# A change to a kernel

A Trainium2 kernel in raw Bass. Each change is traced through the code before it is run; then its result is given, and at the end why.

## The inputs

From the reference program:

~~~python
kernel_name = 'mk_prb_d1_jaxref_r8_a50ee6'
~~~

The reference program's inputs, by name, type and shape:

~~~text
L0_attn_x: float32 [4, 512, 128]
L0_attn_ln1_g: float32 [128]
L0_attn_ln1_b: float32 [128]
L0_attn_ln2_g: float32 [128]
L0_attn_ln2_b: float32 [128]
L0_attn_W_qkv: float32 [128, 384]
L0_attn_W_O: float32 [128, 128]
L0_attn_b_O: float32 [128]
L0_attn_W_ug: float32 [128, 256]
L0_attn_b_ug: float32 [256]
L0_attn_B_w: float32 [128, 128]
L0_attn_A: float32 [128]
L0_attn_C_w: float32 [128, 128]
L0_attn_mlp_W1: float32 [128, 512]
L0_attn_mlp_b1: float32 [512]
L0_attn_mlp_W2: float32 [512, 128]
L0_attn_mlp_b2: float32 [128]
L0_ffn_router_ln_w: float32 [128]
L0_ffn_router_ln_b: float32 [128]
L0_ffn_router_w: float32 [128, 8]
L0_ffn_router_b: float32 [8]
L0_ffn_exp_ln_w: float32 [8, 128]
L0_ffn_exp_ln_b: float32 [8, 128]
L0_ffn_w1: float32 [8, 128, 512]
L0_ffn_b1: float32 [8, 512]
L0_ffn_w2: float32 [8, 512, 128]
L0_ffn_b2: float32 [8, 128]
L0_ffn_out_ln_w: float32 [128]
L0_ffn_out_ln_b: float32 [128]
~~~

## The kernel

This version passes the check below. Parts that the changes do not touch are left out, as marked.

~~~python
from contextlib import ExitStack
import numpy as np
import concourse.bass as bass
from concourse import mybir
ALU = mybir.AluOpType
ACT = mybir.ActivationFunctionType
F32 = mybir.dt.float32
BF16 = mybir.dt.bfloat16
I32 = mybir.dt.int32
U32 = mybir.dt.uint32
AX_X = mybir.AxisListType.X
P = 128
D = 128
NB, SEQ = 4, 512
T = NB * SEQ // P
TB = SEQ // P
H, DH = 16, 8
HG = 4
W = 32
NBLK = SEQ // W
NCH = NBLK // 2
E, FF, K = 8, 512, 2
FC = FF // P
NT = (NB * SEQ * K) // P + E - 1
MB = NB * SEQ // P
EPS = 1e-5
NEG = -1e30
C_ID = 0
C_TRI = C_ID + P
C_HEAD = C_TRI + P
C_BLK = C_HEAD + H
C_MASK = C_BLK + W
C_RESET = C_MASK + 4 * W
C_IE = C_RESET + E * T
C_J = C_IE + E
C_TI = C_J + MB
C_SEL = C_TI + NT
C_ONE = C_SEL + 1
C_ID0 = C_ONE + E
C_PAD = C_ID0 + K * T
C_N = C_PAD + NT
V_G1, V_B1, V_G2, V_B2, V_BU, V_A, V_RW, V_RB = range(8)
V_M1 = 8
V_N = V_M1 + FC
K_W1 = 0
K_W2 = K_W1 + FF
K_EW = K_W2 + FC * D
K_EB = K_EW + 1
K_B1 = K_EB + 1
K_B2 = K_B1 + FC
K_N = K_B2 + D
R_G, R_O, R_M2, R_OB = 0, D, 2 * D, 3 * D
R_N = 4 * D
QR = 32
RP = 3 * QR
RING = 6
STEPS = 12
LEAD = 10
DR = D + 1
MAGIC = 0x5F3759DF
def constants():
    c = np.zeros((P, C_N), np.float32)
    p = np.arange(P)
    c[:, C_ID:C_ID + P] = np.eye(P)
    c[:, C_TRI:C_TRI + P] = p[:, None] < p[None, :]
    c[:, C_HEAD:C_HEAD + H] = p[:, None] // DH == np.arange(H)[None, :]
    c[:, C_BLK:C_BLK + W] = p[:, None] // W == np.arange(W)[None, :] // DH
    q, k = p[:, None] % W, np.arange(2 * W)[None, :]
    band = (k > q) & (k <= q + W)
    c[:, C_MASK:C_MASK + 2 * W] = np.where(band & (k >= W), 0.0, NEG)
    c[:, C_MASK + 2 * W:C_MASK + 4 * W] = np.where(band, 0.0, NEG)
    c[:, C_RESET:C_RESET + E * T] = np.arange(E * T)[None, :] % T != 0
    c[:, C_IE:C_IE + E] = np.arange(E)
    c[:, C_J:C_J + MB] = np.arange(MB) * P
    c[:, C_TI:C_TI + NT] = np.arange(NT)
    c[:, C_ONE:C_ONE + E] = 1.0
    c[:, C_SEL] = p % QR == 0
    for n in range(K * T):
        c[:, C_ID0 + n] = n * P + p
    for n in range(NT):
        c[:, C_PAD + n] = (K * T + n) * P + p
    return c
def program(nc, x_d, const_d, vec_d, row_d, wqkv_d, wo_d, wug_d, bw_d, cw_d, m1_d, m2_d,
            rw_d, rb_d, pk_d, ow_d, out_d):
    xs_d = nc.dram_tensor("sorted_rows", (NT * P, DR), F32).ap()
    es_d = nc.dram_tensor("expert_rows", ((K * T + NT) * P, D), F32).ap()
    mm = nc.tensor.matmul
    ctx = ExitStack()
    with ctx:
        def sb(name, shape, dt=F32):
            return ctx.enter_context(nc.sbuf_tensor(name, shape, dt))
        def bank(name):
            return ctx.enter_context(nc.psum_tensor(name, [P, 512], F32))
        def sem(name):
            return ctx.enter_context(nc.semaphore(name))
# ... lines 96 to 108 left out
        ow = sb("ow", [P, D])
# ... lines 110 to 114 left out
        half = sb("half", [P, T // 2])
# ... lines 116 to 118 left out
        xrow = sb("xrow", [P, T, DR])
        xhat = xrow[:, :, 0:D]
        xn1T = sb("xn1T", [P, T * P])
        acc = xhat
# ... lines 123 to 125 left out
        gw = sb("gw", [P, 4, T])
# ... lines 127 to 159 left out
        ET = E * T
# ... lines 161 to 166 left out
        slotf = early[:, 9 * ET:11 * ET].rearrange("p (k e t) -> p k e t", k=K, e=E)
        logitq = vT[:, :]
        cmpj = early[:, 11 * ET:11 * ET + E * MB].rearrange("p (e j) -> p e j", e=E)
        xg = sb("xg", [P, RING, DR])
        ids = sb("ids", [P, RING], I32)
        pk = sb("pk", [P, RING * K_N])
        xeT = sb("xeT", [P, 2, P])
        heT = sb("heT", [P, 2, FF])
        eo = sb("eo", [P, RING, D])
        rowsk = pk[:, 0:K * T * D].rearrange("p (k t d) -> p k t d", k=K, t=T)
        comb = sb("comb", [P, T, D])
        padding = pk[:, 0:NT * DR].rearrange("p (n d) -> p n d", d=DR)
        st3 = sb("st3", [P, T // 2, 6])
        ln3 = sb("ln3", [P, 4, T // 2])
        rstd3 = sb("rstd3", [P, T])
        nmr3 = sb("nmr3", [P, T // 2])
        GA, GB, GC = bank("GA"), bank("GB"), bank("GC")
        S = [bank("S0"), bank("S1")]
        OV, XT, EO = bank("OV"), bank("XT"), bank("EO")
        XT4 = [GA, GB, S[0], S[1]]
        x_in = [sem(f"x_in{b}") for b in range(NB)]
        w_in = sem("w_in")
        wm_in = sem("wm_in")
        wo_in = sem("wo_in")
        xs_zero = sem("xs_zero")
        zero_set = sem("zero_set")
        rw_set = sem("rw_set")
        pool_ids = sem("pool_ids")
        xy_ready = sem("xy_ready")
        row_ids = sem("row_ids")
        scattered = [sem("scattered0"), sem("scattered1")]
        row_in = [sem(f"row_in{n}") for n in range(RING)]
        pk_in = [sem(f"pk_in{n}") for n in range(RING)]
        row_out = [sem(f"row_out{n}") for n in range(RING)]
        gathered = [sem(f"gathered{b}") for b in range(NB)]
        texp_ready = sem("texp_ready")
        stored = sem("stored")
        pool_const = sem("pool_const")
        xa_ready = sem("xa_ready")
        dve = sem("dve_chain")
        comb_chain = sem("comb_chain")
        pool_setup = sem("pool_setup")
        xh_ready = sem("xh_ready")
        pe_xT = sem("pe_xT")
        act_xT = sem("act_xT")
        act_xn = sem("act_xn")
        nmr_ready = sem("nmr_ready")
        norm1 = sem("norm1")
        act_weigh = sem("act_weigh")
        act_warm = sem("act_warm")
        act_norm3 = sem("act_norm3")
        nmr3_ready = sem("nmr3_ready")
        pool_w3 = sem("pool_w3")
        gates = sem("gates")
        logit_read = sem("logit_read")
        pe_logit = sem("pe_logit")
        diff_ready = sem("diff_ready")
        diff_exp = sem("diff_exp")
        picks_ready = sem("picks_ready")
        pe_rank = sem("pe_rank")
        slots_ready = sem("slots_ready")
        pe_q, pe_k, pe_drive, pe_v, pe_gate = sem("pe_q"), sem("pe_k"), sem("pe_drive"), sem("pe_v"), sem("pe_gate")
        pe_scores, pe_pv, pe_den, pe_y, pe_attn = sem("pe_scores"), sem("pe_pv"), sem("pe_den"), sem("pe_y"), sem("pe_attn")
        pe_hT, pe_mlp1, pe_mlp2 = sem("pe_hT"), sem("pe_mlp1"), sem("pe_mlp2")
        act_q, act_k, act_kx, act_drive, act_gate = sem("act_q"), sem("act_k"), sem("act_kx"), sem("act_drive"), sem("act_gate")
        act_exp, act_y, act_hT, act_gelu = sem("act_exp"), sem("act_y"), sem("act_hT"), sem("act_gelu")
        dve_kx, dve_vx, dve_scan, dve_max = sem("dve_kx"), sem("dve_vx"), sem("dve_scan"), sem("dve_max")
        dve_sub, dve_pT, dve_rden, dve_oT = sem("dve_sub"), sem("dve_pT"), sem("dve_rden"), sem("dve_oT")
        dve_attn, dve_h, dve_acc = sem("dve_attn"), sem("dve_h"), sem("dve_acc")
        var_ready, rstd_ready = sem("var_ready"), sem("rstd_ready")
        pe_xeT, act_xeT, pe_he, act_he, pe_eo, dve_eo = (
            sem("pe_xeT"), sem("act_xeT"), sem("pe_he"), sem("act_he"), sem("pe_eo"), sem("dve_eo"))
        var3_ready, rstd3_ready, out_ready = sem("var3_ready"), sem("rstd3_ready"), sem("out_ready")
        out0_ready = sem("out0_ready")
        block = ctx.enter_context(nc.Block())
        def tok3(ap):
            return ap.rearrange("p (t d) -> p t d", d=D)
        def chain(eng, count):
            def link(ins):
                count[0] += 1
                ins.then_inc(dve, 1)
                eng.wait_ge(dve, count[0])
            return link
        def after(t, k):
            return t[0], t[1] + k
        def tile(t):
            return t[0] * RING + t[1]
        def turn_of(t):
            return t[0] + t[1] // RING
        def exists(t):
            return not isinstance(t[0], int) or 0 <= tile(t) < NT
        def need(eng, semaphore, value):
            if not isinstance(value, int) or value > 0:
                eng.wait_ge(semaphore, value)
        def spread(b):
            heads = [(m, g) for m in range(4) for g in range(HG)]
            n = 6 if isinstance(b, int) and b == 0 else 10
            return heads[:n], heads[n:]
        def sequences(eng, attend, step, start=lambda n: None, end=lambda n: None, unroll=False):
            first = LEAD - 2
            drain = NT - first - (NB - 2) * STEPS
            def lead(n):
                start(n)
                late = n - (STEPS - 2)
                if late >= 0:
                    for s in range(late, late + 1 if n < STEPS - 1 else LEAD):
                        step((0, s - 2))
            attend(0, lead)
            if unroll:
                for b in range(1, NB - 1):
                    attend(b, lambda n: step((0, (b - 1) * STEPS + first + n)))
            else:
                with eng.Fori(1, NB - 1) as b:
                    attend(b, lambda n: step(((b - 1) * (STEPS // RING), first + n)))
            def last(n):
                if n < drain:
                    step((0, NT - drain + n))
                end(n)
            attend(NB - 1, last)
        @block.sync
        def _(sp):
            for b in range(NB):
                sp.dma_start(x[:, b * TB:(b + 1) * TB, :], x_d[b].rearrange("(t p) d -> p t d", p=P)
                             ).then_inc(x_in[b], 16)
            for dst, src in ((const[:, :], const_d), (vec[:, :], vec_d), (rw[:, 0:E], rw_d),
                             (rb[:, :], rb_d.unsqueeze(0).to_broadcast([P, E]))):
                sp.dma_start(dst, src).then_inc(w_in, 16)
            for dst, src in ((wqkv[:, :], wqkv_d), (wug[:, :], wug_d), (bw[:, :], bw_d), (rowf, row_d)):
                sp.dma_start(dst, src).then_inc(wm_in, 16)
            for dst, src in ((wo[:, :], wo_d), (cw[:, :], cw_d), (m1[:, :], m1_d),
                             (m2[:, :, :], m2_d.rearrange("(c p) d -> p c d", p=P)),
                             (ow[:, :], ow_d.unsqueeze(0).to_broadcast([P, D]))):
                sp.dma_start(dst, src).then_inc(wo_in, 16)
            sp.wait_ge(zero_set, 2)
            sp.dma_start(xs_d.rearrange("(n p) d -> p n d", p=P), padding).then_inc(xs_zero, 16)
            def load_packet(t):
                u = t[1] % RING
                need(sp, dve_eo, tile(t) - RING + 1)
                e = sp.value_load(texp[0:1, bass.ds(tile(t), 1)], min_val=0, max_val=E - 1)
                sp.dma_start(pk[:, u * K_N:(u + 1) * K_N], pk_d[bass.ds(e, 1)].rearrange("a p n -> p (a n)")
                             ).then_inc(pk_in[u], 16)
            def load_rows(t):
                u = t[1] % RING
                need(sp, pe_xeT, tile(t) - RING + 1)
                need(sp, pool_ids, tile(t) - RING + 1)
                sp.dma_start(xg[:, u, :], xs_d[bass.ds(tile(t) * P, P), :]).then_inc(row_in[u], 16)
            sp.wait_ge(xs_zero, 16)
            sp.wait_ge(texp_ready, 1)
            for n in range(RING):
                load_packet((0, n))
            for h in range(2):
                sp.wait_ge(scattered[h], 16 * K * T // 2)
            for n in range(RING):
                load_rows((0, n))
            quads = (NT - RING) // RING
            with sp.Fori(0, quads) as j:
                for u in range(RING):
                    load_rows((j, u + RING))
                    load_packet((j, u + RING))
            for n in range((quads + 1) * RING, NT):
                load_rows((0, n))
                load_packet((0, n))
            for u in range(RING):
                sp.wait_ge(row_out[u], 16 * ((NT - 1 - u) // RING + 1))
            for b in range(NB):
                for k in range(K):
                    sp.dma_start(rowsk[:, k, b * TB:(b + 1) * TB, :],
                                 es_d[bass.ds((k * T + b * TB) * P, TB * P), :].rearrange(
                                     "(t p) d -> p t d", p=P)).then_inc(gathered[b], 16)
            def put(tiles):
                sp.dma_start(out_d.rearrange("b (t p) d -> p (b t) d", p=P)[:, tiles, :], comb[:, tiles, :]
                             ).then_inc(stored, 16)
            for b in range(2, NB):
                sp.wait_ge(out_ready, b - 1)
                put(slice(b * TB, b * TB + TB))
            sp.wait_ge(out0_ready, 1)
            put(slice(0, T // 2))
            sp.wait_ge(stored, 16 * (NB - 1))
        @block.gpsimd
        def _(pool):
            pool.memset(rw[:, E:W], 0.0).then_inc(rw_set, 1)
            pool.memset(half[:, :], -0.5).then_inc(pool_const, 1)
            pool.memset(ones[:, :], 1.0).then_inc(pool_const, 1)
            pool.memset(kx[:, :, :, 0:W], 0.0).then_inc(pool_const, 1)
# ... lines 351 to 353 left out
            pool.tensor_copy(padding[:, :, D:DR].rearrange("p n d -> p (n d)").bitcast(I32),
                             const[:, C_PAD:C_PAD + NT]).then_inc(zero_set, 1)
            pool.wait_ge(wm_in, 64)
            pool.tensor_tensor(wdrive[:, :], bw[:, :], wug[:, 0:D], ALU.add).then_inc(pool_setup, 1)
# ... lines 358 to 368 left out
            pool.wait_ge(pool_setup, 7)
            pool.tensor_tensor(rowf, rowf, rowp[:, :], ALU.subtract).then_inc(pool_setup, 1)
            pool.wait_ge(pool_setup, 8)
            pool.tensor_copy(rowp[QR:2 * QR, :], rowf[QR:2 * QR]).then_inc(pool_setup, 1)
# ... lines 373 to 380 left out
            def norm2(b):
                pool.wait_ge(var_ready, b + 1)
                pool.tensor_tensor(ln2[:, 4, :], ln2[:, 3, :], half[:, 0:TB], ALU.pow).then_inc(rstd_ready, 1)
            def add_y(b):
                pool.wait_ge(act_y, b + 2)
                pool.wait_ge(norm1, 3)
                need(pool, rstd_ready, b)
                pool.tensor_tensor(xy[:, :], yS[:, :], xn[:, b * TB:(b + 1) * TB, :].rearrange("p t d -> p (t d)"),
                                   ALU.add).then_inc(xy_ready, 1)
            for k in range(K):
                for h in range(2):
# ... lines 392 to 398 left out
                    if k == 0 and h == 0:
                        pool.wait_ge(slots_ready, 1)
                        pool.wait_ge(xs_zero, 16)
                        pool.wait_ge(xh_ready, NB)
                    for t in range(first, first + T // 2):
                        if k == 1 and t == T - 2:
                            norm2(0)
                        pool.indirect_dma_start(xs_d, bass.IndirectOffsetOnAxis(ap=sloti[:, k, t:t + 1], axis=0),
                                                xrow[:, t, :], None).then_inc(scattered[h], 16)
            def attend(b, beside):
                for n in range(4):
                    beside(n)
                if b:
                    add_y(b)
                for n in range(4, 6):
                    beside(n)
                if b:
                    norm2(b)
                for n in range(6, STEPS):
                    beside(n)
            def take_ids(t):
                u = t[1] % RING
                pool.wait_ge(row_in[u], 16 * turn_of(t) + 16)
                need(pool, row_out[u], 16 * turn_of(t))
                pool.tensor_copy(ids[:, u:u + 1], xg[:, u, D:DR].bitcast(I32)).then_inc(pool_ids, 1)
            def scatter(t):
                u = t[1] % RING
                pool.wait_ge(dve_eo, tile(t) + 1)
                pool.wait_ge(pool_ids, tile(t) + 1)
                pool.indirect_dma_start(es_d, bass.IndirectOffsetOnAxis(ap=ids[:, u:u + 1], axis=0),
                                        eo[:, u, :], None).then_inc(row_out[u], 16)
            def step(t):
                for part, k in ((take_ids, 2), (scatter, 0)):
                    if exists(after(t, k)):
                        part(after(t, k))
            sequences(pool, attend, step, unroll=True)
            def norm3(h):
                pool.wait_ge(var3_ready, h + 1)
                pool.tensor_tensor(rstd3[:, h * T // 2:(h + 1) * T // 2], ln3[:, 3, :], half[:, :], ALU.pow
                                   ).then_inc(rstd3_ready, 1)
            norm3(0)
            pool.wait_ge(rstd3_ready, 1)
            pool.tensor_tensor(nmr3[:, :], ln3[:, 0, :], rstd3[:, 0:T // 2], ALU.mult).then_inc(nmr3_ready, 1)
            norm3(1)
            pool.wait_ge(act_norm3, 1)
            pool.tensor_tensor(comb[:, 0:T // 2, :], comb[:, 0:T // 2, :],
                               ow[:, :].unsqueeze(1).to_broadcast([P, T // 2, D]), ALU.mult).then_inc(pool_w3, 1)
        @block.scalar
        def _(act):
            def norm(tiles):
                for t in tiles:
                    ins = act.activation(xn[:, t, :], x[:, t, :], ACT.Identity, scale=lnt[:, 5, t:t + 1],
                                         bias=lnt[:, 10, t:t + 1])
                ins.then_inc(norm1, 1)
            act.wait_ge(nmr_ready, 1)
            norm(range(T // 4))
            act.wait_ge(w_in, 64)
            def first_norm(b):
                act.activation(xa[:, :] if b == 0 else xn1T[:, b * SEQ:(b + 1) * SEQ], XT4[b][:, :], ACT.Identity,
                               scale=vec[:, V_G1:V_G1 + 1], bias=vec[:, V_B1:V_B1 + 1]
                               ).then_inc(xa_ready if b == 0 else act_xn, 1)
            for b in range(NB):
                act.wait_ge(pe_xT, b + 1)
                if b >= 2:
                    act.wait_ge(pe_logit, b - 1)
                act.activation(xrT[:, b % 2, :], XT4[b][:, :], ACT.Identity,
                               scale=vec[:, V_RW:V_RW + 1], bias=vec[:, V_RB:V_RB + 1]).then_inc(act_xT, 1)
                if b == 0:
                    first_norm(0)
# ... lines 468 to 470 left out
            def start(n):
                if n == 4:
                    norm(range(T // 2, T))
                if n == 1:
                    act.wait_ge(diff_ready, 1)
                    act.activation(gw[:, 2, :], gw[:, 3, :], ACT.Exp).then_inc(diff_exp, 1)
            def warm(function, n):
                need(act, act_warm, n)
                act.activation(spare[:, :], const[:, C_ONE:C_ONE + 1], function).then_inc(act_warm, 1)
            act.sem_inc(act_gelu, FC)
            act.sem_inc(act_y, 1)
            act.wait_ge(pool_const, 3)
            def attend(b, beside):
                act.wait_ge(pe_q, b + 1)
                act.activation(qT[:, :], GA[:, :], ACT.Identity, scale=float(DH) ** -0.5).then_inc(act_q, 1)
                act.wait_ge(pe_k, b + 1)
                act.wait_ge(dve_kx, b + 1)
                need(act, act_kx, b)
                act.activation(kT[:, :], GB[:, :], ACT.Identity).then_inc(act_k, 1)
                beside(0)
                act.wait_ge(pe_drive, b + 1)
                act.wait_ge(dve_scan, b + 1)
                act.activation(drive[:, :], GC[:, :], ACT.Identity, bias=vec[:, V_BU:V_BU + 1]).then_inc(act_drive, 1)
                act.wait_ge(act_k, b + 1)
                act.wait_ge(pe_scores, NCH * b + NCH)
                mine = spread(b)[1]
                for i, (m, g) in enumerate(mine):
                    ins = act.activation(kx[:, m, g, W:], kT[:, :], ACT.Identity,
                                         scale=const[:, C_HEAD + 4 * g + m:C_HEAD + 4 * g + m + 1])
                    if i == len(mine) - 3:
                        beside(1)
                ins.then_inc(act_kx, 1)
                act.wait_ge(pe_gate, b + 2)
                act.activation(gate[:, :], GB[:, :], ACT.Tanh, scale=0.5).then_inc(act_gate, 1)
                beside(2)
                beside(3)
                warm(ACT.Exp, 2 * b)
                for c in range(NCH):
                    act.wait_ge(dve_sub, NCH * b + c + 3)
                    act.wait_ge(dve_pT, NCH * b + c + 1)
                    act.activation(pr[:, c % 2, :], sc[:, c % 2, :], ACT.Exp).then_inc(act_exp, 1)
                act.wait_ge(pe_y, b + 1)
                act.activation(yS[:, :], GA[:, :], ACT.Identity).then_inc(act_y, 1)
                warm(ACT.Gelu, 2 * b + 1)
                for n in range(4, 9):
                    beside(n)
                act.wait_ge(pe_hT, b + 1)
                act.activation(hT[:, :], GB[:, :], ACT.Identity, scale=vec[:, V_G2:V_G2 + 1],
                               bias=vec[:, V_B2:V_B2 + 1]).then_inc(act_hT, 1)
                beside(9)
                act.wait_ge(pe_mlp2, b + 1)
                for c in range(FC):
                    act.wait_ge(pe_mlp1, FC * b + c + 1)
                    act.activation(gT[:, c, :], [GA, GB, GC, GA][c][:, :], ACT.Gelu,
                                   bias=vec[:, V_M1 + c:V_M1 + c + 1]).then_inc(act_gelu, 1)
                for n in range(10, STEPS):
                    beside(n)
            def gelu(t):
                u, i = t[1] % 2, tile(t)
                act.wait_ge(pe_he, i + 1)
                need(act, pe_eo, i - 1)
                b1 = (t[1] % RING) * K_N + K_B1
                for c in range(FC):
                    ins = act.activation(heT[:, u, c * P:(c + 1) * P], S[u][:, c * P:(c + 1) * P], ACT.Gelu,
                                         bias=pk[:, b1 + c:b1 + c + 1])
                ins.then_inc(act_he, 1)
            def rows_T(t):
                i, u, w = tile(t), t[1] % 2, (t[1] % RING) * K_N
                act.wait_ge(pe_xeT, i + 1)
                act.wait_ge(pk_in[t[1] % RING], 16 * turn_of(t) + 16)
                need(act, pe_he, i - 1)
                act.activation(xeT[:, u, :], XT[:, 0:P], ACT.Identity, scale=pk[:, w + K_EW:w + K_EW + 1],
                               bias=pk[:, w + K_EB:w + K_EB + 1]).then_inc(act_xeT, 1)
            def step(t):
                for part, k in ((rows_T, 2), (gelu, 1)):
                    if exists(after(t, k)):
                        part(after(t, k))
            sequences(act, attend, step, start=start)
            act.wait_ge(gates, 3)
            for b in range(NB // 2, NB):
                act.wait_ge(gathered[b], 16 * K)
                for t in range(b * TB, (b + 1) * TB):
                    act.activation(comb[:, t, :], rowsk[:, 0, t, :], ACT.Identity, scale=gw[:, 0, t:t + 1])
                    ins = act.activation(rowsk[:, 1, t, :], rowsk[:, 1, t, :], ACT.Identity, scale=gw[:, 1, t:t + 1])
            ins.then_inc(act_weigh, 1)
            act.wait_ge(nmr3_ready, 1)
            for t in range(T // 2):
                ins = act.activation(comb[:, t, :], comb[:, t, :], ACT.Identity, scale=rstd3[:, t:t + 1],
                                     bias=nmr3[:, t:t + 1])
            ins.then_inc(act_norm3, 1)
        @block.tensor
        def _(pe):
            pe.wait_ge(w_in, 64)
            pe.wait_ge(rw_set, 1)
            def turn(b):
                pe.wait_ge(xh_ready, b + 1)
                for t in range(TB):
                    last = nc.tensor.transpose(XT4[b][:, t * P:(t + 1) * P],
                                               xhat[:, b * TB + t, :], ident)
                last.then_inc(pe_xT, 1)
            def route(b):
                pe.wait_ge(act_xT, b + 1)
                for q in range(4):
                    last = mm(GC[q * W:(q + 1) * W, b * P:(b + 1) * P], rw[:, :],
                              xrT[:, b % 2, :].rearrange("p (t q j) -> p t q j", q=4, j=W)[:, :, q, :],
                              start=True, stop=True)
                last.then_inc(pe_logit, 1)
# ... lines 578 to 582 left out
            def start(n):
                if n == 0:
                    pe.wait_ge(picks_ready, 1)
                    pe.wait_ge(pool_const, 3)
                    mm(XT[:, 0:ET], const[:, C_TRI:C_TRI + P], picks, start=True, stop=True)
                    mm(EO[:, 0:ET], ones[:, :], picks, start=True, stop=True).then_inc(pe_rank, 1)
# ... lines 589 to 595 left out
            def bias_row(out, at):
                mm(out, sel0[:, :], rowp[:, at:at + D].unsqueeze(1).to_broadcast([RP, TB, D]),
                   start=True, stop=False, skip_group_check=True)
            def sums(out, h):
                q, k = slice(h * SEQ // 2, (h + 1) * SEQ // 2), slice(h * NBLK // 2, (h + 1) * NBLK // 2)
                for s in range(2):
                    for g in range(HG):
                        last = mm(out[g * W:(g + 1) * W, q], const[:, C_BLK:C_BLK + W], pT[:, k, g, s, :],
                                  start=(s == 0), stop=(s == 1), skip_group_check=True)
                last.then_inc(pe_den, 1)
            def per_tile(out, lhs, rhs, h=None):
                for t in range(TB) if h is None else range(h * TB // 2, (h + 1) * TB // 2):
                    last = mm(out[:, t * P:(t + 1) * P], lhs[:, t * P:(t + 1) * P], rhs, start=False,
                              stop=(t == TB - 1), skip_group_check=True)
                return last
            def pv(kb, first):
                n = 2 if kb + 1 < NBLK else 1
                lo = pT[:, kb, 0, 1, :]
                for g in range(HG):
                    rhs = bass.AP(lo.tensor, lo.offset + g * 2 * W, [list(lo.ap[0]), [HG * 2 * W - W, n], [1, W]])
                    last = mm(OV[g * W:(g + 1) * W, kb * W:(kb + n) * W], vx[:, kb, g * W:(g + 1) * W], rhs,
                              start=first, stop=(kb == NBLK - 1), skip_group_check=True)
                return last
            def attend(b, beside):
# ... lines 620 to 624 left out
                mm(GC[:, :], wdrive[:, :], xa[:, :], start=True, stop=True).then_inc(pe_drive, 1)
                pe.wait_ge(act_q, b + 1)
                mm(GA[:, :], wv[:, :], xa[:, :], start=True, stop=True).then_inc(pe_v, 1)
                pe.wait_ge(act_k, b + 1)
                pe.wait_ge(pool_setup, 12)
                bias_row(GB[:, :], R_G)
                per_tile(GB, xa, wug[:, D:2 * D]).then_inc(pe_gate, 1)
                for n in range(1, 4):
                    beside(n)
                pe.wait_ge(dve_kx, b + 2)
                pe.wait_ge(act_kx, b + 1)
                if isinstance(b, int) and b == 0:
                    pe.wait_ge(act_xn, NB - 1)
                    pe.wait_ge(wo_in, 16 * 5)
                else:
                    pe.wait_ge(act_he, min(NT, (b - 1) * STEPS + LEAD - 2 + 5) if isinstance(b, int) else
                               (b - 1) * STEPS + LEAD - 2 + 5)
                for c in range(NCH + 3):
                    if c < NCH:
                        pe.wait_ge(dve_sub, NCH * b + c + 1)
                        m0 = maskb[:, 0:4 * W].rearrange("p (a k) -> p a k", a=2).unsqueeze(2).to_broadcast([P, 2, HG, 2 * W]) \
                            if c == 0 else maskb[:, 2 * W:4 * W].unsqueeze(1).to_broadcast([P, 2 * HG, 2 * W])
                        mm(S[c % 2][:, :], identb[:, :], m0, start=True, stop=False, skip_group_check=True)
                        for k in range(2):
                            j = 2 * c + k
                            for m in range(4):
                                last = mm(S[c % 2][m * W:(m + 1) * W, k * 256:(k + 1) * 256],
                                          qT[:, j * W:(j + 1) * W], kx[:, m, :, j * W:(j + 2) * W],
                                          start=False, stop=(k == 1), skip_group_check=True)
                        last.then_inc(pe_scores, 1)
                    if c == 3:
                        pe.wait_ge(dve_scan, b + 2)
                        pe.wait_ge(dve_vx, b + 1)
                        for t in range(TB):
                            last = mm(GA[:, t * P:(t + 1) * P], states[:, t * P:(t + 1) * P], cw[:, :],
                                      start=True, stop=True)
                        last.then_inc(pe_y, 1)
                        pe.wait_ge(dve_acc, b + 1)
                    if c >= 3:
                        n = c - 3
                        pe.wait_ge(dve_pT, NCH * b + n + 3)
                        if n:
                            pv(2 * n - 1, False)
                        last = pv(2 * n, n == 0)
                        if n == NCH // 2:
                            pe.wait_ge(act_drive, b + 1)
                            sums(GC, 0)
                last = pv(NBLK - 1, False)
                last.then_inc(pe_pv, 1)
                pe.wait_ge(act_gate, b + 1)
                sums(GB, 1)
                pe.wait_ge(dve_sub, NCH * b + NCH + 2)
                beside(4)
                pe.wait_ge(dve_rden, 2 * b + 1)
                bias_row(GC[:, :], R_O)
                for h in range(2):
                    pe.wait_ge(dve_oT, 2 * b + h + 1)
                    last = per_tile(GC, oT, wo[:, :], h)
                last.then_inc(pe_attn, 1)
                for n in range(5, 9):
                    beside(n)
                pe.wait_ge(dve_h, b + 1)
                for t in range(TB):
                    last = nc.tensor.transpose(GB[:, t * P:(t + 1) * P], hh[:, t * P:(t + 1) * P], ident)
                last.then_inc(pe_hT, 1)
# ... lines 690 to 710 left out
            def rows_T(t):
                i, u = tile(t), t[1] % RING
                pe.wait_ge(row_in[u], 16 * turn_of(t) + 16)
                need(pe, act_xeT, i)
                nc.tensor.transpose(XT[:, 0:P], xg[:, u, 0:D], ident).then_inc(pe_xeT, 1)
            def layer1(t):
                i, u, w = tile(t), t[1] % 2, (t[1] % RING) * K_N + K_W1
                pe.wait_ge(act_xeT, i + 1)
                pe.wait_ge(pk_in[t[1] % RING], 16 * turn_of(t) + 16)
                need(pe, act_he, i - 1)
                for c in range(FC):
                    last = mm(S[u][:, c * P:(c + 1) * P], pk[:, w + c * P:w + (c + 1) * P], xeT[:, u, :],
                              start=True, stop=True)
                last.then_inc(pe_he, 1)
            def layer2(t):
                i, u, w = tile(t), t[1] % 2, (t[1] % RING) * K_N + K_W2
                pe.wait_ge(act_he, i + 1)
                need(pe, dve_eo, i)
                for c in range(FC):
                    last = mm(EO[:, 0:P], heT[:, u, c * P:(c + 1) * P], pk[:, w + c * P:w + (c + 1) * P],
                              start=(c == 0), stop=(c == FC - 1))
                last.then_inc(pe_eo, 1)
            def step(t):
                for part, k in ((rows_T, 2), (layer1, 1), (layer2, 0)):
                    if exists(after(t, k)):
                        part(after(t, k))
            sequences(pe, attend, step, start=start)
        @block.vector
        def _(v):
# ... lines 740 to 742 left out
            def moments(stats, out, done=dve):
                me, ve, mo, vo = (stats[:, :, n] for n in (1, 2, 4, 5))
                tt(out[:, 0, :], me, mo, ALU.add).then_inc(done, 1)
                tt(out[:, 1, :], me, mo, ALU.subtract).then_inc(done, 1)
                tt(out[:, 2, :], ve, vo, ALU.add).then_inc(done, 1)
                return 3
# ... lines 749 to 759 left out
            v.wait_ge(dve, count[0])
            ts(lnt[:, 0, :], lnt[:, 0, :], 0.5, None, ALU.mult).then_inc(dve, 1)
            count[0] += 1
            link(tt(lnt[:, 1, :], lnt[:, 1, :], lnt[:, 1, :], ALU.mult))
# ... lines 764 to 776 left out
            count[0] += 1
            stt(lnt[:, 10, :], lnt[:, 0, :], -1.0, lnt[:, 5, :], ALU.mult, ALU.mult).then_inc(nmr_ready, 1)
            v.wait_ge(dve, count[0])
            for b in range(NB):
# ... lines 781 to 783 left out
            v.wait_ge(w_in, 64)
            v.wait_ge(pe_logit, NB)
            link(v.transpose(logitq, GC[:, :]))
            link(tt(logit[:, :, :], logitq.rearrange("p (t e) -> p t e", e=W)[:, :, 0:E],
# ... lines 788 to 800 left out
            tt(picks[:, :].rearrange("p (e t) -> p e t", e=E), pick[:, 0, :, :], pick[:, 1, :, :], ALU.add
               ).then_inc(picks_ready, 1)
            tt(gw[:, 3, :], top[:, :, 1], top[:, :, 0], ALU.subtract).then_inc(diff_ready, 1)
            v.wait_ge(pe_rank, 1)
            link(v.tensor_copy(tot[:, :], EO[:, 0:E * T]))
# ... lines 806 to 829 left out
            def start(n):
                if n == 8:
                    v.wait_ge(diff_exp, 1)
                    ts(gw[:, 3, :], gw[:, 2, :], 1.0, None, ALU.add).then_inc(gates, 1)
                    v.wait_ge(gates, 1)
                    v.reciprocal(gw[:, 0, :], gw[:, 3, :]).then_inc(gates, 1)
                    v.wait_ge(gates, 2)
                    tt(gw[:, 1, :], gw[:, 2, :], gw[:, 0, :], ALU.mult).then_inc(gates, 1)
            CH = 11
            k0 = count[0]
            def attend(b, beside):
                n = [0]
                def link1(ins):
                    n[0] += 1
                    ins.then_inc(dve, 1)
                    v.wait_ge(dve, b * CH + k0 + n[0])
                v.wait_ge(act_k, b + 1)
                v.wait_ge(pe_scores, NCH * b + NCH)
                beside(0)
                for i, (m, g) in enumerate(spread(b)[0]):
# ... lines 850 to 866 left out
                for c in range(NCH + 1):
                    if c < NCH:
                        s3 = S[c % 2][:, :].rearrange("p (u k) -> p u k", u=8)
                        v.wait_ge(pe_scores, NCH * b + NCH + c + 1)
                        v.tensor_reduce(smax[:, c % 2, :], s3, AX_X, ALU.max).then_inc(dve_max, 1)
                        v.wait_ge(dve_max, NCH * b + c + 1)
                        if c >= 2:
                            v.wait_ge(act_exp, NCH * b + c - 1)
                        tt(sc[:, c % 2, :].rearrange("p (u k) -> p u k", u=8), s3,
                           smax[:, c % 2, :].unsqueeze(2).to_broadcast([P, 8, 2 * W]), ALU.subtract
                           ).then_inc(dve_sub, 1)
                    if c >= 1:
                        i = c - 1
                        v.wait_ge(act_exp, NCH * b + i + 1)
                        v.transpose(pT[:, 2 * i:2 * i + 2, :, :, :].rearrange("p a g s q -> p (a g s q)"),
                                    pr[:, i % 2, :]).then_inc(dve_pT, 1)
# ... lines 883 to 895 left out
                v.wait_ge(pe_attn, b + 1)
                tt(mix[:, 1, :], GC[:, :], yS[:, :], ALU.subtract).then_inc(dve_attn, 1)
                v.wait_ge(dve_attn, b + 1)
                v.wait_ge(act_gate, b + 1)
# ... lines 900 to 910 left out
                link1(stt(ln2[:, 2, :], ln2[:, 1, :], D / 4, ln2[:, 2, :], ALU.mult, ALU.add))
                ts(ln2[:, 3, :], ln2[:, 2, :], 1.0 / D, EPS, ALU.mult, ALU.add).then_inc(var_ready, 1)
                if not (isinstance(b, int) and b == NB - 1):
                    v.wait_ge(pe_gate, b + 2)
# ... lines 915 to 926 left out
                for h in range(2):
                    v.wait_ge(scattered[h], 16 * K * T // 2)
                tt(acc[:, bass.ds(b * TB, TB), :], tok3(OV[:, :]), tok3(mix[:, 0, :]), ALU.add
                   ).then_inc(dve_acc, 1)
                for k in range(11, STEPS):
                    beside(k)
                assert n[0] == CH, n[0]
            def finish(t):
                i, u, w = tile(t), t[1] % RING, (t[1] % RING) * K_N + K_B2
                v.wait_ge(pe_eo, i + 1)
                need(v, row_out[u], 16 * turn_of(t))
                tt(eo[:, u, :], EO[:, 0:P], pk[:, w:w + D], ALU.add).then_inc(dve_eo, 1)
            def step(t):
                if exists(t):
                    finish(t)
            HT2 = T // 2
            def combine(h):
                n = [h * 9]
                tiles = range(h * HT2, (h + 1) * HT2)
                def link3(ins):
                    n[0] += 1
                    ins.then_inc(comb_chain, 1)
                    v.wait_ge(comb_chain, n[0])
                if h == 0:
                    for t in tiles:
                        v.wait_ge(gathered[t // TB], 16 * K)
                        ins = ts(comb[:, t, :], rowsk[:, 0, t, :], gw[:, 0, t:t + 1], None, ALU.mult)
                    link3(ins)
                    for t in tiles:
                        ins = stt(comb[:, t, :], rowsk[:, 1, t, :], gw[:, 1, t:t + 1], comb[:, t, :], ALU.mult, ALU.add)
                    link3(ins)
                else:
                    v.wait_ge(act_weigh, 1)
                    link3(tt(comb[:, HT2:T, :], comb[:, HT2:T, :], rowsk[:, 1, HT2:T, :], ALU.add))
                for t in tiles:
                    ins = v.bn_stats(st3[:, t % HT2, :], comb[:, t, :])
                link3(ins)
                if h:
                    v.wait_ge(nmr3_ready, 1)
                moments(st3, ln3, comb_chain)
                n[0] += 3
                v.wait_ge(comb_chain, n[0])
                link3(ts(ln3[:, 0, :], ln3[:, 0, :], 0.5 if h else -0.5, None, ALU.mult))
                link3(tt(ln3[:, 1, :], ln3[:, 1, :], ln3[:, 1, :], ALU.mult))
                link3(stt(ln3[:, 2, :], ln3[:, 1, :], D / 4, ln3[:, 2, :], ALU.mult, ALU.add))
                ts(ln3[:, 3, :], ln3[:, 2, :], 1.0 / D, EPS, ALU.mult, ALU.add).then_inc(var3_ready, 1)
                return n[0]
            sequences(v, attend, step, start=start, end=lambda n: combine(0) if n == 10 else None)
            n = combine(1)
            for t in range(HT2, T):
                ins = stt(comb[:, t, :], comb[:, t, :], ln3[:, 0, t % HT2:t % HT2 + 1], ow[:, :],
                          ALU.subtract, ALU.mult)
            ins.then_inc(comb_chain, 1)
            v.wait_ge(comb_chain, n + 1)
            v.wait_ge(rstd3_ready, 2)
            for b in range(2, NB):
                for t in range(b * TB, b * TB + TB):
                    ins = stt(comb[:, t, :], comb[:, t, :], rstd3[:, t:t + 1], acc[:, t, :], ALU.mult, ALU.add)
                ins.then_inc(out_ready, 1)
            v.wait_ge(pool_w3, 1)
            tt(comb[:, 0:HT2, :], comb[:, 0:HT2, :], acc[:, 0:HT2, :], ALU.add).then_inc(out0_ready, 1)
def kernel(**inputs):
    import concourse.bacc as _bacc
    from concourse.bass_utils import run_bass_kernel_spmd as _run
    a = {k: np.ascontiguousarray(v) for k, v in inputs.items()}
    def at(n):
        return a["L0_attn_" + n]
    def ft(n):
        return a["L0_ffn_" + n]
    bug = at("b_ug")
    vec = np.concatenate(
        [np.stack([at("ln1_g"), at("ln1_b"), at("ln2_g"), at("ln2_b"), bug[:D], at("A"), ft("router_ln_w"),
                   ft("router_ln_b")]), at("mlp_b1").reshape(FC, P)]).T
    row = np.zeros((3, QR, R_N), np.float32)
    for at_, n in ((R_G, bug[D:]), (R_O, at("b_O")), (R_M2, at("mlp_b2")), (R_OB, ft("out_ln_b"))):
        row[:, 0, at_:at_ + D] = n
    pk = np.concatenate(
        [ft("w1"), ft("w2").reshape(E, FC, P, D).transpose(0, 2, 1, 3).reshape(E, P, FC * D),
         ft("exp_ln_w")[:, :, None], ft("exp_ln_b")[:, :, None], ft("b1").reshape(E, FC, P).transpose(0, 2, 1),
         np.broadcast_to(ft("b2")[:, None, :], (E, P, D))], axis=2)
    arrays = {
        "x": at("x"), "const": constants(), "vec": np.ascontiguousarray(vec), "row": row.reshape(RP, R_N),
        "wqkv": at("W_qkv"), "wo": at("W_O"), "wug": at("W_ug"), "bw": at("B_w"), "cw": at("C_w"),
        "m1": at("mlp_W1"), "m2": at("mlp_W2"), "rw": ft("router_w"), "rb": ft("router_b"), "pk": np.ascontiguousarray(pk),
        "ow": ft("out_ln_w"),
    }
    nc = _bacc.Bacc("TRN2", target_bir_lowering=False, num_devices=1)
    args = [nc.dram_tensor(f"in_{n}", v.shape, mybir.dt.from_np(v.dtype), kind="ExternalInput").ap()
            for n, v in arrays.items()]
    out = nc.dram_tensor("out_0", (NB, SEQ, D), F32, kind="ExternalOutput").ap()
    program(nc, *args, out)
    r = _run(nc, [{f"in_{n}": v for n, v in arrays.items()}], core_ids=[0])
    return r.results[0]["out_0"]
~~~

## The check

Each version is built for the chip and then run in the instruction-level simulator with its race detector on. The run must end, and the outputs must be finite and agree with the reference within bounds. A version can fail by a data race, a semaphore race, a deadlock, NaN or inf, wrong values, a read of memory that it has not written, or a refusal by the build. The simulator fills memory that was never written with NaN and refuses most reads of bytes that still belong to an earlier tile. The race detector takes semaphore waits and drains, with what follows from them, as order. Queue order serves between TensorE's matmuls and transposes, except in the row-tile case below; on another engine it does not order a compute instruction's write after an earlier compute instruction's read, whatever the distance. It also counts as data races, when nothing orders them, two engines on one PSUM bank and 32-partition quadrant, reads included; two matmuls from different row tiles of one tiling mode into one bank and quadrant; and two Pool instructions in which different Q7 cores both read or both write the same 16 partitions, the cores being counted from each operand's start partition. A wait on an engine's compute instruction covers its earlier compute instructions. Most reads of SBUF or PSUM bytes last written under another tensor's name are refused, padding included.

## Change 1, to the kernel above

~~~diff
--- before.py
+++ after.py
@@ -55,7 +55,7 @@
 RP = 3 * QR
 RING = 6
 STEPS = 12
-LEAD = 10
+LEAD = 8
 DR = D + 1
 MAGIC = 0x5F3759DF
 def constants():
@@ -279,8 +279,8 @@
                 with eng.Fori(1, NB - 1) as b:
                     attend(b, lambda n: step(((b - 1) * (STEPS // RING), first + n)))
             def last(n):
-                if n < drain:
-                    step((0, NT - drain + n))
+                for s in range(2 * n, min(2 * n + 2, drain)):
+                    step((0, NT - drain + s))
                 end(n)
             attend(NB - 1, last)
         @block.sync
@@ -545,14 +545,17 @@
                 for part, k in ((rows_T, 2), (gelu, 1)):
                     if exists(after(t, k)):
                         part(after(t, k))
-            sequences(act, attend, step, start=start)
-            act.wait_ge(gates, 3)
-            for b in range(NB // 2, NB):
-                act.wait_ge(gathered[b], 16 * K)
-                for t in range(b * TB, (b + 1) * TB):
-                    act.activation(comb[:, t, :], rowsk[:, 0, t, :], ACT.Identity, scale=gw[:, 0, t:t + 1])
-                    ins = act.activation(rowsk[:, 1, t, :], rowsk[:, 1, t, :], ACT.Identity, scale=gw[:, 1, t:t + 1])
-            ins.then_inc(act_weigh, 1)
+            def end(n):
+                if n == 5:
+                    act.wait_ge(gates, 3)
+                    for b in range(NB):
+                        act.wait_ge(gathered[b], 16 * K)
+                        for t in range(b * TB, (b + 1) * TB):
+                            act.activation(comb[:, t, :], rowsk[:, 0, t, :], ACT.Identity, scale=gw[:, 0, t:t + 1])
+                            ins = act.activation(rowsk[:, 1, t, :], rowsk[:, 1, t, :], ACT.Identity,
+                                                 scale=gw[:, 1, t:t + 1])
+                        ins.then_inc(act_weigh, 1)
+            sequences(act, attend, step, start=start, end=end)
             act.wait_ge(nmr3_ready, 1)
             for t in range(T // 2):
                 ins = act.activation(comb[:, t, :], comb[:, t, :], ACT.Identity, scale=rstd3[:, t:t + 1],
@@ -637,8 +640,7 @@
                     pe.wait_ge(act_xn, NB - 1)
                     pe.wait_ge(wo_in, 16 * 5)
                 else:
-                    pe.wait_ge(act_he, min(NT, (b - 1) * STEPS + LEAD - 2 + 5) if isinstance(b, int) else
-                               (b - 1) * STEPS + LEAD - 2 + 5)
+                    pe.wait_ge(act_he, NT if isinstance(b, int) else (b - 1) * STEPS + LEAD - 2 + 5)
                 for c in range(NCH + 3):
                     if c < NCH:
                         pe.wait_ge(dve_sub, NCH * b + c + 1)
@@ -666,7 +668,7 @@
                         if n:
                             pv(2 * n - 1, False)
                         last = pv(2 * n, n == 0)
-                        if n == NCH // 2:
+                        if n == NCH - 3:
                             pe.wait_ge(act_drive, b + 1)
                             sums(GC, 0)
                 last = pv(NBLK - 1, False)
@@ -941,23 +943,15 @@
                     finish(t)
             HT2 = T // 2
             def combine(h):
-                n = [h * 9]
+                n = [h * 8]
                 tiles = range(h * HT2, (h + 1) * HT2)
                 def link3(ins):
                     n[0] += 1
                     ins.then_inc(comb_chain, 1)
                     v.wait_ge(comb_chain, n[0])
-                if h == 0:
-                    for t in tiles:
-                        v.wait_ge(gathered[t // TB], 16 * K)
-                        ins = ts(comb[:, t, :], rowsk[:, 0, t, :], gw[:, 0, t:t + 1], None, ALU.mult)
-                    link3(ins)
-                    for t in tiles:
-                        ins = stt(comb[:, t, :], rowsk[:, 1, t, :], gw[:, 1, t:t + 1], comb[:, t, :], ALU.mult, ALU.add)
-                    link3(ins)
-                else:
-                    v.wait_ge(act_weigh, 1)
-                    link3(tt(comb[:, HT2:T, :], comb[:, HT2:T, :], rowsk[:, 1, HT2:T, :], ALU.add))
+                v.wait_ge(act_weigh, 2 * h + 2)
+                link3(tt(comb[:, h * HT2:(h + 1) * HT2, :], comb[:, h * HT2:(h + 1) * HT2, :],
+                         rowsk[:, 1, h * HT2:(h + 1) * HT2, :], ALU.add))
                 for t in tiles:
                     ins = v.bn_stats(st3[:, t % HT2, :], comb[:, t, :])
                 link3(ins)
@@ -970,19 +964,24 @@
                 link3(tt(ln3[:, 1, :], ln3[:, 1, :], ln3[:, 1, :], ALU.mult))
                 link3(stt(ln3[:, 2, :], ln3[:, 1, :], D / 4, ln3[:, 2, :], ALU.mult, ALU.add))
                 ts(ln3[:, 3, :], ln3[:, 2, :], 1.0 / D, EPS, ALU.mult, ALU.add).then_inc(var3_ready, 1)
-                return n[0]
-            sequences(v, attend, step, start=start, end=lambda n: combine(0) if n == 10 else None)
-            n = combine(1)
-            for t in range(HT2, T):
-                ins = stt(comb[:, t, :], comb[:, t, :], ln3[:, 0, t % HT2:t % HT2 + 1], ow[:, :],
-                          ALU.subtract, ALU.mult)
-            ins.then_inc(comb_chain, 1)
-            v.wait_ge(comb_chain, n + 1)
-            v.wait_ge(rstd3_ready, 2)
-            for b in range(2, NB):
+                if h:
+                    for t in tiles:
+                        ins = stt(comb[:, t, :], comb[:, t, :], ln3[:, 0, t % HT2:t % HT2 + 1], ow[:, :],
+                                  ALU.subtract, ALU.mult)
+                    link3(ins)
+            def out(b):
+                v.wait_ge(rstd3_ready, 2)
                 for t in range(b * TB, b * TB + TB):
                     ins = stt(comb[:, t, :], comb[:, t, :], rstd3[:, t:t + 1], acc[:, t, :], ALU.mult, ALU.add)
                 ins.then_inc(out_ready, 1)
+            def end(n):
+                if n == 8:
+                    combine(0)
+                if n == 10:
+                    combine(1)
+                    out(2)
+            sequences(v, attend, step, start=start, end=end)
+            out(3)
             v.wait_ge(pool_w3, 1)
             tt(comb[:, 0:HT2, :], comb[:, 0:HT2, :], acc[:, 0:HT2, :], ALU.add).then_inc(out0_ready, 1)
 def kernel(**inputs):
~~~

### Trace

1. Hunks in order.
- `LEAD` goes from 10 to 8, which moves `first`, `drain` and the count in the PE's `act_he` wait.
- `last(n)` runs two steps per call.
- ACT: weighing moves into `end(5)` and covers all four sequences (`comb`, `rowsk`, `gw`, `gathered`), with four `act_weigh` increments.
- PE: `act_he` is awaited at `NT` for the last sequence.
- PE: `sums(GC, 0)` moves from n = 4 to n = 5.
- DVE: `combine` loses its own weighing and starts its count at `h * 8`.
- DVE: a new `out(b)`; `combine(0)` goes to `end(8)`, `combine(1)` and `out(2)` to `end(10)`, and `out(3)` follows `sequences`.

2. Step numbers. NT = 2048*2/128 + 7 = 39. Now `first` = 6 and `drain` = 39 - 6 - 24 = 9. In `lead`, n = 10 runs s = 0, so step -2; n = 11 runs s = 1..7, so steps -1..5. Sequence 1 runs 6..17 and sequence 2 runs 18..29. `last` starts at 30: n = 0 gives 30, 31; n = 3 gives 36, 37; n = 4 gives 38 alone; from n = 5 the range is empty. Every tile is met once, in order, on each engine. In the Fori form, (b-1)*2*6 + 6 + n agrees with the unrolled form.

3. `act_he` waits. For sequences 1 and 2 the value is (b-1)*12 + 11. By `beside(3)` the PE has run step (b-1)*12 + 9, whose `layer1` is tile (b-1)*12 + 10, so ACT's gelu brings the count to exactly (b-1)*12 + 11. For sequence 3, step 37 runs `layer1` of tile 38 in `beside(3)`, and ACT runs `gelu` of 38 in its own `beside(3)`, before the Exp loop. The count reaches 39, so banks S are free before the scores. No deadlock arises here.

4. Does doubling tangle the engines? In PE `beside(3)`, `layer2` of 37 needs `dve_eo` 37, that is `finish(36)`, which sits in DVE `beside(3)`. The DVE positions of `beside(1)` to `beside(10)` are left out. `beside(0)` is printed after waits on `act_k` and earlier scores, which do not need the current scores. Printed lines show no cycle; the rest stays unseen. `finish(36)` needs the scatter of tile 30, which Pool issues in `beside(0)`.

5. Can ACT block in `end(5)`? It waits `gathered`, which SP issues after every `row_out`, the last being the scatter of tile 38 in Pool `beside(4)`. Pool first runs `add_y(3)`, which waits `act_y` 5; ACT increments that before `beside(4)`. `layer2` of 38 is in PE `beside(4)`, after the scores and before `pe_hT`. None of the printed waits needs ACT's later `hT`. The gates are ready from sequence 0 (`gates` 3). The `rowsk` bytes alias `pk`, and SP's row_out waits follow all `finish` reads of it, which in turn follow ACT's own `gelu` reads. That placement holds.

6. `sums(GC, 0)` at n = 5 reads `pT` blocks 0..7, chunks 0..3. Waits on `dve_pT` only grow with n, so the later place is covered at least as well, and `pe_den` still rises once for GC before GB.

7. Counts in `combine`. First `tt` 1, `bn_stats` 2, moments 5, three links 8: half 0 ends at 8. Half 1 starts at 8, ends that part at 16, and the new `link3` after the `ow` loop waits 17. `act_weigh` is awaited at 2 and then 4, matching increments after sequences 1 and 3. `ln3` reuse: half 1 waits `nmr3_ready` before `moments`, and Pool made `nmr3` after reading `ln3[:, 3, :]` and `ln3[:, 0, :]`.

8. Can `combine(1)` at n = 10 hang on Pool? Pool reaches `norm3(0)` only after `norm2(3)`, which waits `var_ready` 4. DVE's `var_ready` increment must therefore precede `beside(10)`. The place of `beside(10)` is left out; `beside(11)` is printed, after `dve_acc`. This remains a possibility, not a finding.

9. `out(2)` in `end(10)`. It reads `comb` tiles 8..11 after the wait of 17, `rstd3` after `rstd3_ready` 2, and `acc` tiles 8..11. Those were written at the end of sequence 2, and many later DVE instructions have since been awaited by DVE itself, for example the `comb_chain` links. A wait on a later compute instruction of the engine covers the earlier ones, so this read is ordered.

10. `out(3)` after `sequences`: what orders its read of `acc` tiles 12..15? The writer is in the last `attend`: `tt(acc[:, bass.ds(b * TB, TB), :], tok3(OV[:, :]), tok3(mix[:, 0, :]), ALU.add).then_inc(dve_acc, 1)` with b = 3. Following it on DVE is `beside(11)`: `range(22, min(24, 9))` is empty, and `end(11)` matches neither 8 nor 10. Then comes the assert, which emits nothing. Then `out(3)`: `v.wait_ge(rstd3_ready, 2)` and `stt(comb[:, t, :], comb[:, t, :], rstd3[:, t:t + 1], acc[:, t, :], ...)` for t = 12.

11. Does the `rstd3_ready` wait cover the add? Its second increment comes from Pool `norm3(1)`, released by `var3_ready` 2 out of `combine(1)`, in `beside(10)`. The wait was already met in `out(2)`, before the add if that beside precedes the add, as the order `range(11, STEPS)` afterwards shows. So it says nothing about the add. `dve_acc` at 4 is awaited by no printed DVE line between the two.

12. Formerly, `combine(1)` stood between: its `link3` waits on `comb_chain` followed the add and so covered it. The move takes those waits away.

13. Is queue order enough? The Trainium skill's VectorE page states that the drain does not make a same-engine read-after-write safe: a reader right after a writer can see its tail stale unless a semaphore or an intervening op stands between. Here the first `stt` is the next DVE instruction after the add, with 512 elements per partition in flight. The race detector takes waits and drains as order, and neither is present.

14. Rest of the tail. `out0` reads `acc` tiles 0..7, old writes covered by earlier waits, and `pool_w3` orders `comb`. SP waits `out_ready` 1 and 2, which match `out(2)` and `out(3)`.

15. Weighing: the unordered write and read of `acc` tiles 12..15 on VectorE is certain on every schedule. The only rival is the unseen place of `beside(10)`, which could give a hang, but nothing printed shows one. The forecast is a data race reported on `xrow` between the last `dve_acc` add and the `stt` in `out(3)`.

Verdict before the run: it fails with a data race (chance of passing: 6 in 100).

### Result

The version failed with a data race.

~~~text
RaceCondition: Single-core race (core 0)
READ(xrow) without proper synchronization with prior op WRITE(xrow) which is DVE instruction #443, but this READ is only synchronized with DVE instructions through #438.
Prior Instruction I-3649 : DVE TensorTensor wait:S[scattered1]>=256 out=[dt.float32@xrow_set+1548:[[2064, 128], [129, 4], [1, 128]]] in=[dt.float32@OV_set:[[512, 128], [1, 512]], dt.float32@mix_set:[[1536, 128], [1, 512]]] op=AluOpType.add  update:S[dve_acc]++1
Current Instruction I-3651 : DVE TensorScalarPtr wait:S[rstd3_ready]>=2 out=[dt.float32@comb_set+1536:[[2048, 128], [1, 128]]] in=[dt.float32@comb_set+1536:[[2048, 128], [1, 128]], dt.float32@rstd3_set+12:[[16, 128], [1, 1]], dt.float32@xrow_set+1548:[[2064, 128], [1, 128]]] op0=AluOpType.mult reverse0=False op1=AluOpType.add reverse1=False apply_transpose=False is_tensor_scalar_addr=False is_scalar_tensor_tensor=True is_tensor_tensor_scan=False negate_second_output=False 
~~~

## Trying a fix

Steps 10 to 13 found it: DVE instruction #443 (I-3649) is the last `acc` add, I-3651 the first `stt` of `out(3)`, covered only through #438. PE's `dve_acc` wait of `b + 1` before `pv` implies one initial increment, so the last add makes `NB + 1`.

~~~diff
--- before.py
+++ after.py
@@ -982,4 +982,5 @@
                     out(2)
             sequences(v, attend, step, start=start, end=end)
+            v.wait_ge(dve_acc, NB + 1)
             out(3)
             v.wait_ge(pool_w3, 1)
~~~

The new wait is met only when the last add has completed, so `out(3)` and the later `acc` read follow it. The value rests on a left-out initial increment, but PE could not start the first `pv` without it. A miscount would hang or leave the race. The remaining tail waits match in number, so a hidden second fault seems unlikely. Chance of passing: 91 in 100.

The patched version passed the check.

The run confirms that the build and the simulator accept the wait, and that 5 is reachable; the patched version was not run on a chip. The count was inferred from PE's printed wait, since the initial increment is left out. The patch cures the fault and keeps the whole change. Moving the `ow` loop with its `link3` behind `sequences` would also supply order, but only if `out(2)`, which reads the result of that loop, moved behind it as well.

## Why change 1 failed

The rule, from the check, is that queue order on VectorE does not order a read after a write; a drain, or a wait on the write or on a later compute instruction of the engine, does. Before the change, the `link3` waits of `combine(1)` stood behind the add.

The VectorE page agrees that the DRAIN gives no such safety, but one intervening DVE op removes the measured effect. Here the next `stt` reads the head, and the tail in tile 15 is read three ops later. Harm on a chip is unclear.

The trace in hindsight. Steps 10 to 13 decided it.

Step 11's "`dve_acc` at 4" implies a wrong count: the value after the last add is 5, the `NB + 1` that the patched version awaits. The finding stands, since no wait on that semaphore is printed there.

Step 8's doubt rested on left-out lines. It is settled: the failing run reached the reading instruction past `rstd3_ready` ≥ 2, so `norm3(1)` ran, and the patched version ran to its end. That also settles step 4.

To carry over. When a block with chained waits is moved ahead of a write on VectorE, or on any other engine but TensorE, check whether those waits were what ordered a later read of that write on the same engine; a wait already met before the write orders nothing after it.
